# A change to a kernel

A Trainium2 kernel in raw Bass. Each change is traced through the code before it is run; then its result is given, and at the end why.

## The inputs

The reference program's inputs, by name, type and shape:

~~~text
x: float32 [8, 512, 256]
ctx_768: float32 [8, 64, 192]
L0_xattn_ln1_w: float32 [256]
L0_xattn_ln1_b: float32 [256]
L0_xattn_ln2_w: float32 [192]
L0_xattn_ln2_b: float32 [192]
L0_xattn_ln3_w: float32 [256]
L0_xattn_ln3_b: float32 [256]
L0_xattn_Wq: float32 [256, 256]
L0_xattn_Wkv: float32 [192, 512]
L0_xattn_Wproj: float32 [256, 256]
L0_xattn_bproj: float32 [256]
L0_xattn_W1: float32 [256, 1024]
L0_xattn_b1: float32 [1024]
L0_xattn_W2: float32 [1024, 256]
L0_xattn_b2: float32 [256]
L1_xattn_Wq1: float32 [256, 1024]
L1_xattn_Wk1: float32 [256, 1024]
L1_xattn_Wv1: float32 [256, 1024]
L1_xattn_Wo1: float32 [1024, 256]
L1_xattn_bo1: float32 [256]
L1_xattn_Wq2: float32 [256, 1024]
L1_xattn_Wk2: float32 [192, 1024]
L1_xattn_Wv2: float32 [192, 1024]
L1_xattn_Wo2: float32 [1024, 256]
L1_xattn_bo2: float32 [256]
L1_xattn_Wp: float32 [256, 2048]
L1_xattn_bp: float32 [2048]
L1_xattn_Wf: float32 [1024, 256]
L1_xattn_bf: float32 [256]
L1_xattn_g1: float32 [256]
L1_xattn_b1: float32 [256]
L1_xattn_g2: float32 [256]
L1_xattn_b2: float32 [256]
L1_xattn_g3: float32 [256]
L1_xattn_b3: float32 [256]
~~~

## The kernel

This version passes the check below. Parts that the changes do not touch are left out, as marked.

~~~python
import numpy as np
import concourse.bass as bass
from concourse import mybir
from concourse.alu_op_type import AluOpType as ALU
from contextlib import ExitStack
from dataclasses import dataclass
FP = mybir.dt.float32
FR = mybir.dt.float32r
ACT = mybir.ActivationFunctionType
AX = mybir.AxisListType
NB, NT, C, CC, NK, FF = 8, 512, 256, 192, 64, 1024
EPS = 1e-5
# ... lines 13 to 16 left out
NR, NF, NALL = 20480, 3616, 29064
# ... lines 18 to 21 left out
        self.sem, self.base, self.step = sem, base, step
# ... lines 23 to 31 left out
class Engine:
    def __init__(self, eng):
        self.eng, self.passed = eng, {}
    def wait_ge(self, event, i):
        value = event(i)
        if i < 0 or self.passed.get(event.sem.name, 0) >= value:
            return
        self.passed[event.sem.name] = value
        self.eng.wait_ge(event.sem, value)
@dataclass
class Job:
    key: str
    hi: object
    lo: object
# ... lines 46 to 52 left out
def shaped(a, off, dims):
    v = a[:, off:off + int(np.prod(dims))]
    names = "abcd"[:len(dims)]
    if len(dims) > 1:
        v = v.rearrange("p (" + " ".join(names) + ") -> p " + " ".join(names), **dict(zip(names, dims)))
    return v
class Area:
    def __init__(self, a, size, base=0):
        self.a, self.size, self.at = a, size, base
    def take(self, *dims):
        off = self.at
        self.at += int(np.prod(dims))
        assert self.at <= self.size, (self.at, self.size)
        return shaped(self.a, off, dims)
    def pair(self, *dims):
        return self.take(*dims), self.take(*dims)
def f32(ap):
    return ap.bitcast(FP)
def flat(v):
    return v.rearrange("p a b -> p (a b)")
def build(nc, x, ctx_in, par, con, bias, wts, out):
    es = ExitStack()
    with es:
        R = es.enter_context(nc.sbuf_tensor("R", [128, NR], FR))
        F = es.enter_context(nc.sbuf_tensor("F", [128, NF], FP))
        PS = es.enter_context(nc.psum_tensor("PS", [128, 4096], FP))
        xs = nc.dram_tensor("xs", [NB, NT, C], FP, kind="Internal").ap()
# ... lines 80 to 85 stand in the diff
                sems[name] = es.enter_context(nc.semaphore(name))
                counts[name] = 0
            e = Event(sems[name], counts[name], step)
            counts[name] += step * count
            return e
        def steps(name):
            return Steps(es.enter_context(nc.semaphore(name)))
        pe, act, dve = Engine(nc.tensor), Engine(nc.scalar), Engine(nc.vector)
        pool, sp = Engine(nc.gpsimd), Engine(nc.sync)
        dve_step, pool_step = steps("dve_step"), steps("pool_step")
        def bank(i, n=1):
            return PS[:, 512 * i:512 * (i + n)]
# ... lines 98 to 105 left out
        def act_copy(o, i, **k):
            return nc.scalar.activation(o, i, ACT.Identity, **k)
        def pool_copy(o, i):
            return nc.gpsimd.tensor_scalar(o, i, 1.0, 1.0, ALU.mult, ALU.mult)
        def dve_rest(o, i, hi):
            return nc.vector.tensor_tensor(o, i, f32(hi), ALU.subtract)
        def pool_rest(o, i, hi):
            return nc.gpsimd.tensor_tensor(o, i, f32(hi), ALU.subtract)
        ra, fa = Area(R, NR), Area(F, NF)
        ident, prm = fa.take(128), fa.take(NPAR)
        ve, rstd, mhalf = fa.take(4), fa.take(4), fa.take(4)
        stt, mv = fa.take(4, 6), fa.take(4, 2)
        X0 = [fa.take(4, C) for _ in range(2)]
        brow = fa.take(C)
        mx4, sm4, rc4 = fa.take(16), fa.take(16), [fa.take(16) for _ in range(2)]
        shift = fa.take(4)
        xt = fa.take(4, C)
        xf = xt.rearrange("p a b -> p (a b)").rearrange("p (a b) -> p a b", a=2)
        ns = [ra.pair(2, NT) for _ in range(2)]
        slot = [ra.take(4096) for _ in range(4)]
# ... lines 126 to 156 left out
        def sp_load(st, b, src):
            i = x_at(st, b)
            sp.wait_ge(x_out[i], store_no[st, b] - 1)
            if st:
                sp.wait_ge(x_out[x_at(BEFORE[st], b)], store_no[BEFORE[st], b])
            nc.sync.dma_start(xbuf(st, b), view(src, b)).then_inc(x_in[i].sem, 16)
        def sp_store(st, b, dst, added, n):
            sp.wait_ge(added, n)
            nc.sync.dma_start(view(dst, b), xbuf(st, b)).then_inc(x_out[x_at(st, b)].sem, 16)
        def sp_bias(i):
            sp.wait_ge(x_bias, 8 * i - 1)
# ... lines 168 to 194 left out
        def ln_scale_act(k, src):
            act.wait_ge(ln_shift, k - 1)
            act.wait_ge(ln_nl, k - 1)
            for q in range(4):
                m = act_copy(xt[:, q, :], src[:, q, :], scale=rstd[:, q:q + 1], bias=shift[:, q:q + 1])
# ... lines 200 to 204 left out
        def ln_add(queue, st, b):
            xv = xbuf(st, b)
            queue.wait_ge(ln_unit, 1 + 8 * st + b)
            queue.wait_ge(bias_in, st)
            queue.eng.tensor_tensor(xv, xv, brow.unsqueeze(1).to_broadcast([128, 4, C]), ALU.add
# ... lines 210 to 214 left out
        def ln_affine(k, wcol, bcol, b0):
            act.wait_ge(ln_tr, k)
            for h in range(2):
                act_copy(xf[:, h, :], bank(b0 + h), scale=prm[:, wcol + h:wcol + h + 1],
                         bias=prm[:, bcol + h:bcol + h + 1]).then_inc(ln_aff.sem, 1)
        def ln_split_dve(k, b):
# ... lines 221 to 223 left out
            dve_rest(ns[b % 2][1], xf, ns[b % 2][0]).then_inc(ln_nl.sem, 1)
        def ln_split_pool(k, to):
            pool.wait_ge(ln_aff, 2 * k + 1)
            pool_copy(to[0], xf).then_inc(ln_nh.sem, 1)
            pool.wait_ge(ln_nh, k)
            pool_rest(to[1], xf, to[0]).then_inc(ln_nl.sem, 1)
        def place(key):
            at = {"w1": 1, "w2": 2, "q1": 0, "k1": 3, "v1": 1, "o1": 2, "q2": 0, "k2": 3, "v2": 1, "o2": 2}
            if key in ("p", "f"):
                return {"p": p_w, "f": f_w}[key]
            if key in at:
                i, off, n = at[key], 0, 2048
                dims = (8, C) if key in ("w2", "o1", "q2", "o2") else (2, 1024)
# ... lines 237 to 239 left out
            return shaped(slot[i], off, dims), shaped(slot[i], off + n, dims)
        every, n_port, n_rest = [], [0] * 8, [0, 0]
        def jobs_of(keys, stage, pool_share=3):
            jobs, ports = [], stage.shape[1] // 512
            for key in keys:
                hi, lo = place(key)
                rows, cols = wts[key].shape
                for k in range((rows + 127) // 128):
                    n = min(128, rows - 128 * k)
                    for c0 in range(0, cols, 512):
                        c1 = min(cols, c0 + 512)
                        i, by_pool = len(jobs) % ports, len(jobs) % pool_share == 0
                        jobs.append(Job(key, hi[0:n, k, c0:c1], lo[0:n, k, c0:c1], wts[key][128 * k:128 * k + n, c0:c1],
# ... lines 253 to 258 left out
        def wait_weights(queue, *keys):
            for job in every:
                if job.key in keys:
                    queue.wait_ge(w_lo_pool if job.by_pool else w_lo_dve, job.rest)
        def sp_weight(jobs, i):
# ... lines 264 to 266 left out
            if before:
                sp.wait_ge(w_lo_pool if before[-1].by_pool else w_lo_dve, before[-1].rest)
            nc.sync.dma_start(jobs[i].stage, jobs[i].src).then_inc(w_in[jobs[i].port].sem, 16)
        def dve_weight(job):
            dve.wait_ge(w_in[job.port], job.load)
            nc.vector.tensor_copy(job.hi, job.stage).then_inc(w_hi.sem, 1)
            dve_weight_rest(job)
        def act_weight(job):
            act.wait_ge(w_in[job.port], job.load)
            act_copy(job.hi, job.stage).then_inc(w_hi.sem, 1)
        def dve_weight_rest(job):
            if not job.by_pool:
                dve.wait_ge(w_hi, job.number)
                dve_rest(job.lo, job.stage, job.hi).then_inc(w_lo_dve.sem, 1)
        def pool_weight(job):
            if job.by_pool:
                pool.wait_ge(w_hi, job.number)
                pool_rest(job.lo, job.stage, job.hi).then_inc(w_lo_pool.sem, 1)
        def ok(v, n):
# ... lines 286 to 296 stand in the diff
                KT, Q1 = ra.take(2, 2, NT), ra.pair(2, NT)
                VB = [ra.take(1168) for _ in range(2)]
                PT1 = ra.pair(8, 256)
                OT1 = ra.pair(512)
                h1 = [ra.pair(NT) for _ in range(3)]
                ns1 = [ra.pair(2, NT) for _ in range(2)]
                stage1 = fa.take(3 * 1024)
                E1 = [stage1[:, 1024 * i:1024 * i + 1024] for i in range(3)]
                X1 = [X0[0], *(fa.take(4, C) for _ in range(3)), X0[1]]
                w12_stage = fa.take(3 * 512)
                hf1 = [w12_stage[:, 512 * i:512 * i + 512] for i in range(3)]
                brow1 = fa.take(C)
                kd_b = [shaped(slot[3], 2048 * i, (2, 2, NT)) for i in range(2)]
        with nc.sbuf_tensor("R3", [128, 24576], FR) as r, nc.sbuf_tensor("F3", [128, NALL - 24576], FP) as g:
            ra, fa = Area(r, 24576), Area(g, NALL - 24576)
            ka, kb, qa, qb = [[[ra.take(NT) for _ in range(2)] for _ in range(2)] for _ in range(4)]
            v3_s = [ra.pair(4, 2, 192) for _ in range(2)]
            p3_at = ra.at
            P3 = ra.pair(4, 2 * NT)
            o3_s = [ra.pair(NT) for _ in range(2)]
            wk = fa.take(6 * 512)
            pst3 = [wk[:, 1024 * i:1024 * i + 1024] for i in range(2)]
            OA, OB = wk[:, 2048:2560], wk[:, 2560:3072]
            RS3 = fa.take(NT)
            M3 = fa.take(4, 128)
            SQ3, SR3 = [fa.take(8) for _ in range(2)], [fa.take(8) for _ in range(2)]
        with (nc.sbuf_tensor("R4", [128, p3_at], FR) as r, nc.sbuf_tensor("F4", [128, 6144], FP) as g,
              nc.sbuf_tensor("R5", [128, 4096], FR) as r2, nc.sbuf_tensor("F5", [128, 2048], FP) as g2,
              nc.sbuf_tensor("R6", [128, 2048], FR) as r3, nc.sbuf_tensor("F6", [128, NALL - p3_at - 14336], FP) as g3):
            ra, fa = Area(r, p3_at), Area(g, 6144)
            p_w, f_w = ra.pair(2, 2 * FF), ra.pair(8, C)
            h4 = [ra.pair(NT) for _ in range(2)]
            E4, X4_own = [fa.take(1024) for _ in range(3)], [fa.take(4, C) for _ in range(3)]
            X4 = [X0[1], *X4_own, X0[0]]
            ra = Area(r2, 4096)
            PT = ra.pair(8, 128)
            ns4 = [ra.pair(2, NT), Area(r3, 2048).pair(2, NT)]
            w4_stage = Area(g2, 2048).take(2048)
            hf4, gf4 = [[w4_stage[:, 1024 * i + 512 * k:1024 * i + 512 * k + 512] for k in range(2)] for i in range(2)]
            brow4 = Area(g3, NALL - p3_at - 14336).take(C)
            g_b = [shaped(slot[i], 0, (8, 2, 2, 128)) for i in (0, 3)]
            vw_b = [shaped(slot[i], 0, (8, 2, 256)) for i in (1, 2)]
        XB = {0: X1, 2: [X0[1], X0[0]], 3: X4}
        g0 = jobs_of(("k2", "q2", "v2", "o2"), stage5)
        g1 = jobs_of(("kv", "q", "proj"), stage1)
        g2 = jobs_of(("w1", "w2"), w12_stage, 1)
        g3 = jobs_of(("k1", "q1", "v1"), stage1, 2)
        g4 = jobs_of(("o1",), wk[:, 2048:3072])
        g5 = jobs_of(("p", "f"), w4_stage)
        W5k, W5q, W5v, W5o = place("k2"), place("q2"), place("v2"), place("o2")
        head = (slice(0, 64), slice(64, 128))
        ctx_at = event("ctx_in", 1, 16)
        ctx_tr, ctx_hi, ctx_lo = event("ctx_tr", 2), event("ctx_hi", 2), event("ctx_lo", 2)
        vb_zero = event("v_zero", 1)
        yn_hi, yn_lo = event("yn_hi", 2), event("yn_lo", 2)
# ... lines 352 to 360 stand in the diff
            nc.sync.dma_start(xt[:, :, 0:CC], ctx_in.rearrange("b s c -> (b s) c").rearrange("(q p) c -> p q c", p=128)
                              ).then_inc(ctx_at.sem, 16)
            for i in range(8):
                sp_weight(g0, i)
            sp_load(0, 0, x)
            for i in range(8, len(g0)):
                sp_weight(g0, i)
            sp_bias(0)
            sp.wait_ge(w_hi, g0[-1].number)
            for i in range(6):
                sp_weight(g1, i)
            for b in range(1, 5):
                sp_load(0, b, x)
# ... lines 374 to 383 stand in the diff
                pe.wait_ge(ctx_at, 0)
                transposes(bank(k), xt, k, n).then_inc(ctx_tr.sem, 1)
            pe.wait_ge(ln_unit, 0)
            for k, n in ((0, 128), (1, 64)):
                m = transposes(bank(6 + k), xt, k, n)
            m.then_inc(ln_tr.sem, 1)
            for s in range(9):
                p = s - 1
                if s < 8:
                    pe.wait_ge(ctx_lo, 1)
                    pe.wait_ge(kt5_lo, s - 1)
                    wait_weights(pe, "k2")
# ... lines 396 to 398 left out
                    m.then_inc(kt5_mm.sem, 1)
                    pe.wait_ge(vt5_lo, s - 1)
                    wait_weights(pe, "v2")
                    for k, n in ((0, 128), (1, 64)):
                        m = mm3(bank(1), [v[0:n, k, 128 * s:128 * s + 128] for v in W5v], [v[0:n, k, :] for v in cT],
                                k == 0, k == 1)
                    m.then_inc(vt5_mm.sem, 1)
                if s == 0:
                    ln_transpose(1, 4)
                if p >= 0:
                    pe.wait_ge(kt5_lo, p)
# ... lines 410 to 415 stand in the diff
                                m = nc.tensor.matmul(bank(2 + 2 * k + a), W5q[wx][rows, p, 128 * k:128 * k + 128],
                                                     kt5[p % 2][kx][rows, :], start=wx + kx == 0, stop=wx == 1)
                        m.then_inc(g5_mm.sem, 1)
                    pe.wait_ge(vt5_lo, p)
                    wait_weights(pe, "o2")
# ... lines 421 to 434 stand in the diff
            for k, n in ((0, 128), (1, 64)):
                act.wait_ge(ctx_tr, k)
                act_copy(cT[0][0:n, k, :], bank(k)[0:n, :]).then_inc(ctx_hi.sem, 1)
            for job in g0[:4]:
                act_weight(job)
            act.wait_ge(ln_tr, 0)
            for to, done in ((xf, ln_aff), (yn[0], yn_hi)):
                for k, n in ((0, 128), (1, 64)):
                    act_copy(to[0:n, k, :], bank(6 + k)[0:n, :], scale=prm[0:n, P_LN2W + k:P_LN2W + k + 1],
                             bias=prm[0:n, P_LN2B + k:P_LN2B + k + 1]).then_inc(done.sem, 1)
            for job in g0[4:16]:
# ... lines 446 to 450 left out
            for s in range(9):
                p = s - 1
                if s < 8:
                    act.wait_ge(kt5_mm, s)
                    act.wait_ge(g5_mm, 2 * (s - 2) + 1)
                    act_copy(kt5[s % 2][0], bank(0)).then_inc(kt5_hi.sem, 1)
                    act.wait_ge(vt5_mm, s)
                    act.wait_ge(vw5_mm, 4 * (s - 2) + 3)
                    act.wait_ge(vb_zero, 0)
                    for rows in head:
                        m = act_copy(vb5[s % 2][0][rows, :, rows], bank(1)[rows, :].rearrange("p (b s) -> p b s", b=NB))
                    m.then_inc(vt5_hi.sem, 1)
# ... lines 463 to 475 stand in the diff
            ln_stats(cx, CC)
            for k, n in ((0, 128), (1, 64)):
                dve.wait_ge(ctx_hi, k)
                dve_rest(cT[1][0:n, k, :], bank(k)[0:n, :], cT[0][0:n, k, :]).then_inc(ctx_lo.sem, 1)
            dve.wait_ge(ctx_tr, 1)
            ln_scale(0, cx, CC)
            for job in g0[:4]:
                dve_weight_rest(job)
            ln_x_stats(0, 0)
            for k, n in ((0, 128), (1, 64)):
                dve.wait_ge(ln_aff, k)
                dve.wait_ge(yn_hi, k)
                dve_rest(yn[1][0:n, k, :], xf[0:n, k, :], yn[0][0:n, k, :]).then_inc(yn_lo.sem, 1)
# ... lines 489 to 491 left out
            for s in range(9):
                p = s - 1
                if s < 8:
                    dve.wait_ge(kt5_hi, s)
                    dve_rest(kt5[s % 2][1], bank(0), kt5[s % 2][0]).then_inc(kt5_lo.sem, 1)
                    dve.wait_ge(vt5_hi, s)
                    for rows in head:
                        m = dve_rest(vb5[s % 2][1][rows, :, rows], bank(1)[rows, :].rearrange("p (b s) -> p b s", b=NB),
                                     vb5[s % 2][0][rows, :, rows])
                    m.then_inc(vt5_lo.sem, 1)
                if s == 0:
# ... lines 503 to 514 stand in the diff
                nc.gpsimd.memset(f32(v[0]), 0.0)
                m = nc.gpsimd.memset(f32(v[1]), 0.0)
            m.then_inc(vb_zero.sem, 1)
            ln_pool_rstd(0)
            for job in g0[:4]:
                pool_weight(job)
            ln_pool_rstd(1)
            for job in g0[4:]:
                pool_weight(job)
            ln_add(pool, 0, 0)
        def after_products(queue):
            for i in range(2):
                queue.wait_ge(g5_out[i], 3)
                queue.wait_ge(vw5_out[i], 3)
# ... lines 529 to 558 left out
        def sp_attention0():
# ... lines 560 to 564 left out
            sp.wait_ge(kt_lo, 1)
            sp.wait_ge(k0_zero, 0)
            keys(0)
            keys(1)
            sp.wait_ge(w_hi, g1[-1].number)
            for i in range(3):
                sp_weight(g2, i)
            for i in loop0:
                b = i // 4
                if i == 2:
                    sp.wait_ge(x_bias, 0)
# ... lines 576 to 579 left out
                if i % 4 == 0 and 0 < b < NB - 1:
                    sp.wait_ge(sc0_mm, i - 1)
# ... lines 582 to 588 left out
                if i == N0 + 2:
                    sp.wait_ge(t0_mm, 2 * N0 - 1)
# ... lines 591 to 597 left out
        def pe_attention0():
# ... lines 599 to 671 left out
            for g in range(2):
                pe.wait_ge(yn_lo, 1)
                pe.wait_ge(g5_dve, 7)
# ... lines 675 to 717 left out
        def act_attention0():
            def query(b):
                for g in range(2):
                    act.wait_ge(q0_mm, 2 * b + g)
                    act.wait_ge(sc0_mm, 4 * b - 1)
                    act_copy(Q1[0][:, g, :], bank(g)).then_inc(q0_hi.sem, 1)
            def value(b):
# ... lines 725 to 727 left out
                for a in range(2):
                    for g in range(2):
                        to, src = values_at(VB[0], a, g)
                        m = act_copy(to, src)
                m.then_inc(v0_hi.sem, 1)
            def turned(c, half):
                act.wait_ge(t0_mm, 2 * c + half)
                act.wait_ge(av0_mm, c // 2 - 1)
                act_copy(turned0_at(PT1[0], c, half), quarter(bank(turn_bank[half]))).then_inc(t0_hi.sem, 1)
# ... lines 737 to 743 left out
            act.wait_ge(g5_mm, 15)
            for job in g1:
                act_weight(job)
            for g in range(2):
                act.wait_ge(kt_mm, g)
                act_copy(KT[:, 0, g, :], bank(4 + g)).then_inc(kt_hi.sem, 1)
            query(0)
            value(0)
            for i in loop0:
# ... lines 753 to 775 left out
                if i % 2 == 1 and ok((i - 3) // 2, 2 * NB):
# ... lines 777 to 779 left out
                    act_copy(OT1[0], bank(3)).then_inc(o0_hi.sem, 1)
# ... lines 781 to 789 left out
        def dve_attention0():
            def heads(v):
                return v.rearrange("p (h s) -> p h s", h=16)
            def query(b):
                for g in range(2):
                    dve.wait_ge(q0_hi, 2 * b + g)
                    dve_rest(Q1[1][:, g, :], bank(g), Q1[0][:, g, :]).then_inc(q0_lo.sem, 1)
            def value(b):
                dve.wait_ge(v0_hi, b)
                for a in range(2):
                    for g in range(2):
                        to, src = values_at(VB[1], a, g)
                        m = dve_rest(to, src, values_at(VB[0], a, g)[0])
                m.then_inc(v0_lo.sem, 1)
            def turned(c, half):
                dve.wait_ge(t0_hi, 2 * c + half)
                dve_rest(turned0_at(PT1[1], c, half), quarter(bank(turn_bank[half])), turned0_at(PT1[0], c, half)).then_inc(t0_lo.sem, 1)
# ... lines 807 to 821 left out
            def rests(n):
                dve.wait_ge(h_hi, n)
                dve_rest(h1[n % 3][1], hf1[n % 3], h1[n % 3][0]).then_inc(h_lo.sem, 1)
            for job in g1:
                dve_weight_rest(job)
            for g in range(2):
                dve.wait_ge(kt_hi, g)
                dve_rest(KT[:, 1, g, :], bank(4 + g), KT[:, 0, g, :]).then_inc(kt_lo.sem, 1)
            query(0)
            value(0)
            for i in loop0:
# ... lines 833 to 861 left out
                if i % 2 == 1 and ok((i - 3) // 2, 2 * NB):
                    dve.wait_ge(o0_hi, (i - 3) // 2)
                    dve_rest(OT1[1], bank(3), OT1[0]).then_inc(o0_lo.sem, 1)
# ... lines 865 to 883 left out
        def pool_attention0():
# ... lines 885 to 893 left out
            pool.wait_ge(vw5_mm, 31)
# ... lines 895 to 930 left out
        def after_attention0(queue):
            queue.wait_ge(down_mm, NM - 1)
            queue.wait_ge(gelu, NM - 1)
            queue.wait_ge(w_lo_dve, [j.rest for j in g3 if not j.by_pool][-1])
            queue.wait_ge(w_lo_pool, [j.rest for j in g3 if j.by_pool][-1])
            queue.wait_ge(h_lo, NM - 1)
            for b in (6, 7):
                queue.wait_ge(x_out[x_at(0, b)], store_no[0, b])
# ... lines 939 to 945 left out
        k3_hi, k3_dup, k3_lo = event("k_hi", 2 * N3), event("k_set", 2 * N3), event("k_lo", 2 * N3)
        k3_clear, k3_zero = event("k_clear", 2), event("k_zero", 2)
        v3_mm, v3_hi, v3_lo = event("v_mm", N3), event("v_hi", N3), event("v_lo", N3)
        b3_mm, b3_max = event("b_mm", 4 * N3), event("b_max", 4 * N3)
        nm3_mm, nm3_neg = event("nm_mm", N3), event("nm_neg", N3)
        c3_mm, e3 = event("c_mm", 4 * N3), event("exp", 4 * N3)
        p3_hi, p3_lo = event("p_hi", 4 * N3), event("p_lo", 4 * N3)
        d3_mm, d3_sum, d3_out = event("d_mm", 4 * N3), event("d_sum", N3), event("d_out", N3)
        rec3, mul3, o3_hi, o3_lo = event("rec", N3), event("o_mul", N3), event("o_hi", N3), event("o_lo", N3)
        o3_mm, o3_add = event("o_mm", N3), event("x_add", N3)
        sum3 = [event(f"sum_in{i}", N3, 16) for i in range(2)]
# ... lines 957 to 973 stand in the diff
            act.wait_ge(v_in[b % 2], b // 2)
# ... lines 975 to 986 stand in the diff
            return 2 * ((e - 1) // 2)
        def out3_bank(e, half):
            return (4, 5)[half] if e == N3 - 1 else (2, 7)[half]
        def sp_attention1():
            sp_weight(g4, 0)
            sp_weight(g4, 1)
            ahead = sp_attention2()
            for s in loop3:
                d = s - 1
                b, p = divmod(max(s, 0), 8)
                for j in range(4):
                    if ok(d - 1, N3) and j == 0:
                        k, i = (d - 1) % 2, (d - 1) // 2
                        sp.wait_ge(rec3, d - 1)
                        nc.sync.dma_start(sd[k][0:1024].rearrange("(p k) -> p k", k=8), SR3[k]).then_inc(out3[k].sem, 16)
                        sp.wait_ge(out3[k], i)
                        sp.wait_ge(mul3, d - 2)
# ... lines 1004 to 1006 left out
                    if ok(d, N3) and j == 3:
                        sp.wait_ge(d3_sum, d)
                        sp.wait_ge(rec3, d - 2)
# ... lines 1010 to 1017 left out
                    at = tail3(s, j)
                    if at == 0:
                        sp.wait_ge(qk_mm, 2 * N3 - 1)
                        sp_keys(0)
                        sp.wait_ge(v3_mm, N3 - 1)
                        sp_values(0)
                    for _ in range(early4.get(at, 0)):
# ... lines 1025 to 1029 left out
            for _ in ahead:
                pass
        def pe_attention1():
# ... lines 1033 to 1100 left out
            for s in loop3:
# ... lines 1102 to 1104 left out
                for j in range(4):
# ... lines 1106 to 1150 left out
                    for _ in range(early4.get(tail3(s, j), 0)):
# ... lines 1152 to 1155 left out
            for _ in ahead:
                pass
        def act_attention1():
            def project(u, n):
                i, src = u % 2, bank(2 + n)
                act.wait_ge(qk_mm, 2 * u + n)
                if n == 0:
                    act.wait_ge(c3_mm, 4 * (u - 2) + 3)
                    for h in range(2):
                        act_copy(qa[i][h][top, :], src[64 * h:64 * h + 64, :])
                        act_copy(qa[i][h][low, :], src[64 * h:64 * h + 64, :]).then_inc(q3_hi.sem, 1)
                else:
                    for h in range(2):
                        act_copy(ka[i][h][top, :], src[64 * h:64 * h + 64, :]).then_inc(k3_hi.sem, 1)
# ... lines 1170 to 1175 left out
            for s in loop3:
                t, u, d = s, s + 1, s - 1
                b, p = divmod(max(t, 0), 8)
                for j in range(4):
# ... lines 1180 to 1185 left out
                    if ok(u, N3) and j == 1:
# ... lines 1187 to 1192 left out
                        for c in range(2):
                            m = act_copy(v3_s[g % 2][0][:, tt, :, 128 * c:128 * c + 64], src[:, :, :, 64 * c:64 * c + 64])
                        m.then_inc(v3_hi.sem, 1)
                    if ok(d, N3) and j == 3:
                        act.wait_ge(d3_mm, 4 * d + 3)
                        act.wait_ge(sum3[(d - 1) % 2], 2 * ((d - 1) // 2) + 1)
                        wait_weights(act, "o1")
                        act_copy(OB[64:65, :], bank(4)[64:65, :])
                        act_copy(OB[0:1, :], bank(5)[0:1, :]).then_inc(d3_sum.sem, 1)
                        act.wait_ge(o3_lo, d - 1)
                        act_copy(OA[0:64, :], bank(4)[0:64, :])
                        act_copy(OA[64:128, :], bank(5)[64:128, :]).then_inc(d3_out.sem, 1)
                    if ok(u, N3) and j == 3:
                        act.wait_ge(nm3_mm, u)
                        act.wait_ge(c3_mm, 4 * (u - 2) + 3)
                        act.wait_ge(k3_clear, u % 2)
# ... lines 1209 to 1217 stand in the diff
                        ln_affine(18 + b, *((P_G1, P_B1) if b + 1 < NB else (P_G2, P_B2)), 6)
            for _ in ahead:
                pass
        def dve_attention1():
            def project(u, n):
                i, src = u % 2, bank(2 + n)
                for h in range(2):
                    hs = src[64 * h:64 * h + 64, :]
                    if n == 0:
                        dve.wait_ge(q3_hi, 2 * u + h)
                        nc.vector.tensor_tensor(qb[i][h][top, :], hs, f32(qa[i][h])[top, :], ALU.subtract
# ... lines 1229 to 1242 left out
            def rests(n):
                if 0 <= n < 4 * N3:
                    dve.wait_ge(p3_hi, n)
                    dve_rest(P3[1][:, n % 4, :], pst3[n % 2], P3[0][:, n % 4, :]).then_inc(p3_lo.sem, 1)
# ... lines 1247 to 1253 left out
            for s in loop3:
# ... lines 1255 to 1257 left out
                for j in range(4):
# ... lines 1259 to 1271 left out
                    if ok(u, N3) and j == 1:
# ... lines 1273 to 1276 left out
                        for c in range(2):
                            cs = slice(128 * c, 128 * c + 64)
                            m = dve_rest(s_[1][:, tt, :, cs], src[:, :, :, 64 * c:64 * c + 64], s_[0][:, tt, :, cs])
# ... lines 1280 to 1299 left out
                    for _ in range(early4.get(tail3(s, j), 0)):
# ... lines 1301 to 1305 left out
            for _ in ahead:
                pass
        def pool_attention1():
# ... lines 1309 to 1314 left out
            for s in loop3:
# ... lines 1316 to 1318 left out
                for j in range(4):
# ... lines 1320 to 1326 left out
                        pool.wait_ge(d3_out, f)
                        nc.gpsimd.tensor_tensor(OA, OA, RS3, ALU.mult).then_inc(mul3.sem, 1)
                        pool.wait_ge(mul3, f)
                        pool.wait_ge(o3_mm, 2 * ((f - 2) // 2) + 1)
                        pool_copy(o3_s[f % 2][0], OA).then_inc(o3_hi.sem, 1)
                        pool.wait_ge(o3_hi, f)
                        pool_rest(o3_s[f % 2][1], OA, o3_s[f % 2][0]).then_inc(o3_lo.sem, 1)
                    if ok(t, N3):
                        pool.wait_ge(e3, 4 * t + j)
                        pool.wait_ge(d3_mm, 4 * (t - 1) + j)
                        pool_copy(P3[0][:, j, :], pst3[j % 2]).then_inc(p3_hi.sem, 1)
# ... lines 1338 to 1347 stand in the diff
                        ln_split_pool(18 + b, ns[(b + 1) % 2])
                    if more and j == 0 and p == 4:
                        ln_pool_rstd(18 + b)
                if more and p == 4:
# ... lines 1352 to 1358 stand in the diff
        t4_mm, t4_hi, t4_lo = event("t_mm", 2 * N4), event("t_hi", 2 * N4), event("t_lo", 2 * N4)
        o4_mm, o4_add = event("out_mm", N4), event("out_add", N4)
        up4_mm, gelu4, gate4 = event("up_mm", 2 * NM), event("gelu", NM), event("gate", NM)
        h4_hi, h4_lo, down4_mm = event("h_hi", NM), event("h_lo", NM), event("down_mm", NM)
        res4 = event("res", 2 * NB)
        norm4, number4 = {}, {("x", 0): 25}
        for i in loop4:
            kind = "x" if i % 4 == 0 and i > 0 or i == 2 else "g" if i % 4 == 2 and i >= 6 else None
            b = i // 4 + 1 if kind == "x" else (i - 6) // 4
            if kind and b < NB:
                norm4[i] = kind, b, 25 + len(number4)
                number4[kind, b] = 25 + len(number4)
# ... lines 1371 to 1384 stand in the diff
            sp_keys(1)
            for i in loop4:
                b = i // 4
                if i == 2:
                    sp.wait_ge(p3_lo, 4 * N3 - 1)
                    for k in range(4):
                        sp_weight(g5, k)
                    sp_load(3, 2, xs)
                if i == 4:
                    sp.wait_ge(o3_mm, N3 - 1)
                    sp_values(1)
                    sp.wait_ge(x_bias, 24)
                    nc.sync.dma_start(brow4, bias[4].partition_broadcast(128)).then_inc(bias_in.sem, 16)
                if i % 4 == 1 and 0 < b < NB - 2:
                    sp_load(3, b + 2, xs)
                if 2 <= i < LAG:
                    for k in range(3 * i - 2, 3 * i + 1):
                        sp_weight(g5, k)
                if i % 4 == 0 and 0 < b < NB - 1:
                    sp.wait_ge(sc_mm, i - 1)
                    sp_keys(b + 1)
# ... lines 1406 to 1412 stand in the diff
                sp.wait_ge(x_out[x_at(3, b)], store_no[3, b])
        def pe_attention2():
            def turn(c, half):
                pe.wait_ge(p4_mul, c)
                pe.wait_ge(t4_lo, 2 * c + half - 1)
                for k in range(4):
                    pr = 4 * half + k
                    m = nc.tensor.transpose(bank(2)[:, 128 * k:128 * k + 128], E4[c % 3][:, 128 * pr:128 * pr + 128], ident)
                m.then_inc(t4_mm.sem, 1)
# ... lines 1422 to 1428 stand in the diff
                if c - 1 in norm4 and c - 1 >= LAG:
                    pe.wait_ge(ln_aff, 2 * norm4[c - 1][2] + 1)
                for half in range(2):
                    o = bank(half).rearrange("p (a s) -> p a s", a=4)
                    for k in range(2):
                        m = mm3(o, [v[:, k, 128 * q:128 * q + 128] for v in ns[b % 2]],
                                [g_b[b % 2][:, 4 * half:4 * half + 4, hl, k, :] for hl in range(2)], k == 0, k == 1)
                m.then_inc(sc_mm.sem, 1)
# ... lines 1437 to 1443 stand in the diff
                            pr == 0, pr == 7)
                m.then_inc(o4_mm.sem, 1)
            def up(n):
                b, m_ = divmod(n, 8)
                pe.wait_ge(ln_nl, number4["g", b])
                wait_weights(pe, "p")
                for g in (1, 0):
                    pe.wait_ge(gelu4 if g else gate4, n - 1)
                    c0 = FF * g + 128 * m_
                    for k in range(2):
                        m = mm3(bank(4 + g), [v[:, k, c0:c0 + 128] for v in p_w], [v[:, k, :] for v in ns4[b % 2]],
# ... lines 1455 to 1468 left out
            for i in loop4:
                c, n = i - 2, 2 * (i - LAG)
                if i == 2:
                    pe.wait_ge(o3_add, N3 - 3)
                if ok(c, N4):
                    turn(c, 0)
                if ok(i, N4):
                    scores(i)
                if ok(c, N4):
# ... lines 1478 to 1482 left out
                if ok(c, N4):
                    output(c)
                if i in norm4:
                    if i >= LAG:
                        pe.wait_ge(sc_sub, min(i, N4 - 1))
# ... lines 1488 to 1493 left out
        def act_attention2():
            def turned(c, half):
                act.wait_ge(t4_mm, 2 * c + half)
                act.wait_ge(o4_mm, c - 1)
                act_copy(flat(PT[0][:, 4 * half:4 * half + 4, :]), bank(2)).then_inc(t4_hi.sem, 1)
            def gelus(n):
# ... lines 1500 to 1502 left out
                act.wait_ge(w_lo_pool, [j.rest for j in g5 if j.by_pool][-1])
                act.wait_ge(w_lo_dve, [j.rest for j in g5 if not j.by_pool][-1])
                nc.scalar.activation(gf4[n % 2], bank(5), ACT.Gelu, bias=prm[:, P_FBP + 8 + m_:P_FBP + 9 + m_]
                                     ).then_inc(gelu4.sem, 1)
            for i in loop4:
                c, n = i - 2, 2 * (i - LAG)
                if i == 2:
                    act.wait_ge(d3_mm, 4 * N3 - 1)
                if ok(c, N4):
# ... lines 1512 to 1515 left out
                if ok(i, N4):
# ... lines 1517 to 1520 left out
                for kind, b, half in products_at(i):
                    (act_keys if kind == "k" else act_values)(b, half)
                if i in norm4:
                    kind, _, k = norm4[i]
# ... lines 1525 to 1528 left out
        def dve_attention2():
            def heads(v):
                return v.rearrange("p (h s) -> p h s", h=16)
            def turned(c, half):
                dve.wait_ge(t4_hi, 2 * c + half)
                dve_rest(flat(PT[1][:, 4 * half:4 * half + 4, :]), bank(2), flat(PT[0][:, 4 * half:4 * half + 4, :])
# ... lines 1535 to 1558 left out
            def rests(n):
                dve.wait_ge(h4_hi, n)
                dve_rest(h4[n % 2][1], hf4[n % 2], h4[n % 2][0]).then_inc(h4_lo.sem, 1)
            for i in loop4:
                c, n = i - 2, 2 * (i - LAG)
                if ok(c, N4):
# ... lines 1565 to 1567 left out
                if ok(i - 1, N4):
                    sums(i - 1)
                if ok(i, N4):
                    largest(i)
                if ok(c, N4):
                    turned(c, 1)
                if ok(i, N4):
# ... lines 1575 to 1590 left out
                if ok(c, N4):
# ... lines 1592 to 1608 left out
        def pool_attention2():
# ... lines 1610 to 1613 left out
            for i in loop4:
                n = 2 * (i - LAG)
# ... lines 1616 to 1622 left out
                if ok(i - 1, N4):
# ... lines 1624 to 1631 left out
                for kind, b, half in products_at(i):
                    (pool_keys if kind == "k" else pool_values)(b, half)
# ... lines 1634 to 1652 left out
        def _(e):
            sp_products()
            sp_attention0()
            after_attention0(sp)
            sp_attention1()
        @block.tensor
        def _(e):
# ... lines 1660 to 1664 left out
        def _(e):
# ... lines 1666 to 1670 left out
        def _(e):
# ... lines 1672 to 1676 left out
        def _(e):
# ... lines 1678 to 1681 left out
_W = {"kv": "L0_xattn_Wkv", "q": "L0_xattn_Wq", "proj": "L0_xattn_Wproj", "w1": "L0_xattn_W1",
      "w2": "L0_xattn_W2", "q1": "L1_xattn_Wq1", "k1": "L1_xattn_Wk1", "v1": "L1_xattn_Wv1",
      "o1": "L1_xattn_Wo1", "q2": "L1_xattn_Wq2", "k2": "L1_xattn_Wk2", "v2": "L1_xattn_Wv2",
      "o2": "L1_xattn_Wo2", "p": "L1_xattn_Wp", "f": "L1_xattn_Wf"}
# ... lines 1686 to 1694 left out
def kernel(**inputs):
# ... lines 1696 to 1703 left out
    for k, name in _W.items():
        arrays["w_" + k] = np.ascontiguousarray(a[name].T if k == "q2" else a[name])
    t = {k: nc.dram_tensor("in_" + k, v.shape, mybir.dt.from_np(v.dtype), kind="ExternalInput").ap()
         for k, v in arrays.items()}
    out = nc.dram_tensor("out_0", (NB, NT, C), FP, kind="ExternalOutput").ap()
# ... lines 1709 to 1711 left out
~~~

## The check

Each version is built for the chip and then run in the instruction-level simulator with its race detector on. The run must end, and the outputs must be finite and agree with the reference within bounds. A version can fail by a data race, a semaphore race, a deadlock, NaN or inf, wrong values, a read of memory that it has not written, or a refusal by the build. The simulator fills memory that was never written with NaN and refuses most reads of bytes that still belong to an earlier tile.

## Change 1, to the kernel above

~~~diff
--- before.py
+++ after.py
@@ -80,6 +80,8 @@
         sd = nc.dram_tensor("sd", [4, 4096], FP, kind="Internal").ap()
         gd = nc.dram_tensor("gd", [NB, 128, 8, 256], FP, kind="Internal").ap()
         vd = nc.dram_tensor("vd", [NB, 128, 8, 256], FP, kind="Internal").ap()
+        gd2 = nc.dram_tensor("gd2", [2, 128, 8, 2, 256], FP, kind="Internal").ap()
+        vd2 = nc.dram_tensor("vd2", [2, 128, 8, 2, 256], FP, kind="Internal").ap()
         sems, counts = {}, {}
         def event(name, count, step=1):
             if name not in sems:
@@ -286,11 +288,14 @@
             return 0 <= v < n
         with nc.sbuf_tensor("Y", [128, 2048], FR) as y:
             yn = Area(y, 2048).pair(2, NT)
-            with nc.sbuf_tensor("R0", [128, 6528], FR) as r, nc.sbuf_tensor("F0", [128, 12288], FP) as g:
-                ra, fa = Area(r, 6528), Area(g, 12288)
+            with nc.sbuf_tensor("R0", [128, 6528], FR) as r, nc.sbuf_tensor("F0", [128, 6144], FP) as g:
+                ra, fa = Area(r, 6528), Area(g, 6144)
                 kt5, vb5 = [ra.pair(NT) for _ in range(2)], [ra.pair(8, 128) for _ in range(2)]
-                gs5, vs5 = [fa.take(8, 256) for _ in range(2)], [fa.take(8, 256) for _ in range(2)]
-                stage5 = fa.take(8 * 512)
+                gs5, vs5 = [fa.take(6, 256) for _ in range(2)], [fa.take(6, 256) for _ in range(2)]
+                with nc.sbuf_tensor("S0", [128, 4096], FP) as stage5_at:
+                    stage5 = Area(stage5_at, 4096).take(4096)
+                with nc.sbuf_tensor("S1", [128, 4096], FR) as split5:
+                    gr5, vr5 = [[shaped(split5, 2048 * k + 1024 * i, (2, 2, 256)) for i in range(2)] for k in range(2)]
                 cT = ns[1]
             with nc.sbuf_tensor("R1", [128, 18816], FR) as r, nc.sbuf_tensor("F1", [128, 8200], FP) as g:
                 ra, fa = Area(r, 18816), Area(g, 8200)
@@ -352,9 +357,10 @@
         kt5_mm, kt5_hi, kt5_lo = event("kt_mm", 8), event("kt_hi", 8), event("kt_lo", 8)
         vt5_mm, vt5_hi, vt5_lo = event("v_mm", 8), event("v_hi", 8), event("v_lo", 8)
         g5_mm, g5_act, g5_dve = event("g_mm", 16), event("g_act", 8), event("g_dve", 8)
+        g5_hi, g5_lo, vw5_hi = event("g_hi", 16), event("g_lo", 16), event("vw_hi", 8)
         vw5_mm, vw5_act, vw5_dve = event("vw_mm", 32), event("vw_act", 16), event("vw_dve", 16)
-        g5_out = [event(f"g_out{i}", 4, 16) for i in range(2)]
-        vw5_out = [event(f"vw_out{i}", 4, 16) for i in range(2)]
+        g5_out = [event(f"g_out{i}", 4, 32) for i in range(2)]
+        vw5_out = [event(f"vw_out{i}", 4, 32) for i in range(2)]
         def sp_products():
             nc.sync.dma_start(ident, con[:, K_ID:K_ID + 128]).then_inc(par_in.sem, 16)
             nc.sync.dma_start(prm, par).then_inc(par_in.sem, 16)
@@ -374,10 +380,13 @@
             for p in range(8):
                 sp.wait_ge(g5_act, p)
                 sp.wait_ge(g5_dve, p)
-                nc.sync.dma_start(gd[:, :, p, :].rearrange("b p w -> p b w"), gs5[p % 2]).then_inc(g5_out[p % 2].sem, 16)
+                nc.sync.dma_start(gd[2:, :, p, :].rearrange("b p w -> p b w"), gs5[p % 2]).then_inc(g5_out[p % 2].sem, 16)
+                sp.wait_ge(g5_lo, 2 * p + 1)
+                nc.sync.dma_start(gd2[:, :, p].rearrange("b p h w -> p b h w"), f32(gr5[p % 2])).then_inc(g5_out[p % 2].sem, 16)
                 sp.wait_ge(vw5_act, 2 * p + 1)
                 sp.wait_ge(vw5_dve, 2 * p + 1)
-                nc.sync.dma_start(vd[:, :, p, :].rearrange("b p w -> p b w"), vs5[p % 2]).then_inc(vw5_out[p % 2].sem, 16)
+                nc.sync.dma_start(vd[2:, :, p, :].rearrange("b p w -> p b w"), vs5[p % 2]).then_inc(vw5_out[p % 2].sem, 16)
+                nc.sync.dma_start(vd2[:, :, p].rearrange("b p h w -> p b h w"), f32(vr5[p % 2])).then_inc(vw5_out[p % 2].sem, 16)
         def pe_products():
             for k, n in ((0, 128), (1, 64)):
                 pe.wait_ge(par_in, 1)
@@ -410,6 +419,7 @@
                     wait_weights(pe, "q2")
                     for k in range(2):
                         pe.wait_ge(g5_dve if k else g5_act, p - 1)
+                        pe.wait_ge(g5_lo, 2 * p - 2 + k)
                         pe.wait_ge(ln_aff, 3)
                         for wx, kx in ((0, 0), (0, 1), (1, 0)):
                             for a, rows in enumerate(head):
@@ -421,14 +431,16 @@
                     for i in range(4):
                         pe.wait_ge(vw5_dve if i % 2 else vw5_act, 2 * p + i // 2 - 1)
                         pe.wait_ge(yn_hi, 1)
-                        for b in (2 * i, 2 * i + 1):
+                        for b in (2 * vw5_pair(i), 2 * vw5_pair(i) + 1):
                             m = mm3(bank(6 + i % 2)[:, 256 * (b % 2):256 * (b % 2) + 256], [v[:, b, :] for v in vb5[p % 2]],
                                     [v[:, p, :] for v in W5o], True, True)
                         m.then_inc(vw5_mm.sem, 1)
         def g5_view(v, k):
             return v.rearrange("p b (k a s) -> p k a b s", k=2, a=2)[:, k]
-        def g5_bank(k):
-            return bank(2 + 2 * k, 2).rearrange("p (a b s) -> p a b s", a=2, b=NB)
+        def g5_bank(k, lo=2, hi=NB):
+            return bank(2 + 2 * k, 2).rearrange("p (a b s) -> p a b s", a=2, b=NB)[:, :, lo:hi, :]
+        def vw5_pair(i):
+            return (i + 1) % 4
         def vw5_bank(i):
             return bank(6 + i % 2).rearrange("p (b c) -> p b c", b=2)
         def act_products():
@@ -463,13 +475,19 @@
                 if s == 0:
                     ln_affine(1, P_LN1W, P_LN1B, 4)
                 if p >= 0:
+                    wait_weights(act, "k2", "q2", "v2", "o2")
                     act.wait_ge(g5_out[p % 2], p // 2 - 1)
                     act.wait_ge(g5_mm, 2 * p)
                     act_copy(g5_view(gs5[p % 2], 0), g5_bank(0)).then_inc(g5_act.sem, 1)
+                    act_copy(g5_view(gr5[p % 2][:, :, 0, :], 0), g5_bank(0, 0, 2)).then_inc(g5_hi.sem, 1)
+                    act.wait_ge(g5_mm, 2 * p + 1)
+                    act_copy(g5_view(gr5[p % 2][:, :, 0, :], 1), g5_bank(1, 0, 2)).then_inc(g5_hi.sem, 1)
                     act.wait_ge(vw5_out[p % 2], p // 2 - 1)
                     for i in (0, 2):
                         act.wait_ge(vw5_mm, 4 * p + i)
                         act_copy(vs5[p % 2][:, 2 * i:2 * i + 2, :], vw5_bank(i)).then_inc(vw5_act.sem, 1)
+                    act.wait_ge(vw5_mm, 4 * p + 3)
+                    act_copy(vr5[p % 2][:, :, 0, :], vw5_bank(3)).then_inc(vw5_hi.sem, 1)
         def dve_products():
             cx = xt[:, :, 0:CC]
             dve.wait_ge(ctx_at, 0)
@@ -503,12 +521,17 @@
                     ln_split_dve(1, 0)
                 if p >= 0:
                     dve.wait_ge(g5_out[p % 2], p // 2 - 1)
-                    dve.wait_ge(g5_mm, 2 * p + 1)
-                    nc.vector.tensor_copy(g5_view(gs5[p % 2], 1), g5_bank(1)).then_inc(g5_dve.sem, 1)
+                    for k in range(2):
+                        dve.wait_ge(g5_hi, 2 * p + k)
+                        if k == 1:
+                            nc.vector.tensor_copy(g5_view(gs5[p % 2], 1), g5_bank(1)).then_inc(g5_dve.sem, 1)
+                        hi, lo = [g5_view(gr5[p % 2][:, :, h, :], k) for h in range(2)]
+                        dve_rest(lo, g5_bank(k, 0, 2), hi).then_inc(g5_lo.sem, 1)
                     dve.wait_ge(vw5_out[p % 2], p // 2 - 1)
-                    for i in (1, 3):
-                        dve.wait_ge(vw5_mm, 4 * p + i)
-                        nc.vector.tensor_copy(vs5[p % 2][:, 2 * i:2 * i + 2, :], vw5_bank(i)).then_inc(vw5_dve.sem, 1)
+                    dve.wait_ge(vw5_mm, 4 * p + 1)
+                    nc.vector.tensor_copy(vs5[p % 2][:, 2:4, :], vw5_bank(1)).then_inc(vw5_dve.sem, 1)
+                    dve.wait_ge(vw5_hi, p)
+                    dve_rest(vr5[p % 2][:, :, 1, :], vw5_bank(3), vr5[p % 2][:, :, 0, :]).then_inc(vw5_dve.sem, 1)
         def pool_products():
             nc.gpsimd.memset(mhalf, -0.5).then_inc(mhalf_set.sem, 1)
             for v in vb5:
@@ -957,17 +980,34 @@
         out3 = [event(f"rec_out{i}", N3 // 2, 16) for i in range(2)]
         in3 = [event(f"rec_in{i}", N3, 16) for i in range(2)]
         g_in, v_in = [[event(f"{n}_in{i}", NB // 2, 16) for i in range(2)] for n in ("g", "v")]
-        g_hi, g_lo, vw_hi, vw_lo = [event(n, 2 * NB) for n in ("g_hi", "g_lo", "vw_hi", "vw_lo")]
+        g_hi, g_lo, vw_hi, vw_lo = [event(n, 2 * NB - 4) for n in ("g_hi", "g_lo", "vw_hi", "vw_lo")]
         def sp_keys(b):
-            nc.sync.dma_start(f32(g_b[b % 2])[:, :, 1, :, :].rearrange("p a k w -> p a (k w)"), gd[b]).then_inc(g_in[b % 2].sem, 16)
+            to = f32(g_b[b % 2]).rearrange("p a h k w -> p a h (k w)")
+            if b < 2:
+                nc.sync.dma_start(to, gd2[b]).then_inc(g_in[b].sem, 16)
+            else:
+                nc.sync.dma_start(to[:, :, 1, :], gd[b]).then_inc(g_in[b % 2].sem, 16)
         def sp_values(b):
-            nc.sync.dma_start(f32(vw_b[b % 2])[:, :, 1, :], vd[b]).then_inc(v_in[b % 2].sem, 16)
+            if b < 2:
+                nc.sync.dma_start(f32(vw_b[b]), vd2[b]).then_inc(v_in[b].sem, 16)
+            else:
+                nc.sync.dma_start(f32(vw_b[b % 2])[:, :, 1, :], vd[b]).then_inc(v_in[b % 2].sem, 16)
+        def wait_keys(queue, b):
+            if b < 2:
+                queue.wait_ge(g_in[b], 0)
+            else:
+                queue.wait_ge(g_lo, 2 * b - 3)
+        def wait_values(queue, b):
+            if b < 2:
+                queue.wait_ge(v_in[b], 0)
+            else:
+                queue.wait_ge(vw_lo, 2 * b - 3)
         def act_keys(b, half):
             act.wait_ge(g_in[b % 2], b // 2)
             v = g_b[b % 2][:, 4 * half:4 * half + 4]
             act_copy(v[:, :, 0], f32(v)[:, :, 1]).then_inc(g_hi.sem, 1)
         def pool_keys(b, half):
-            pool.wait_ge(g_hi, 2 * b + half)
+            pool.wait_ge(g_hi, 2 * b - 4 + half)
             v = g_b[b % 2][:, 4 * half:4 * half + 4]
             pool_rest(v[:, :, 1], f32(v)[:, :, 1], v[:, :, 0]).then_inc(g_lo.sem, 1)
         def act_values(b, half):
@@ -975,12 +1015,12 @@
             v = vw_b[b % 2][:, 4 * half:4 * half + 4]
             act_copy(v[:, :, 0], f32(v)[:, :, 1]).then_inc(vw_hi.sem, 1)
         def pool_values(b, half):
-            pool.wait_ge(vw_hi, 2 * b + half)
+            pool.wait_ge(vw_hi, 2 * b - 4 + half)
             v = vw_b[b % 2][:, 4 * half:4 * half + 4]
             pool_rest(v[:, :, 1], f32(v)[:, :, 1], v[:, :, 0]).then_inc(vw_lo.sem, 1)
         def tail3(s, j):
             return 4 * (s - (N3 - 1)) + j - 1
-        early4 = {6: 1, 8: 3}
+        early4, early4_pool = {6: 1, 8: 3}, {6: 1, 8: 2, 9: 1}
         def after3(b):
             return (2, b + 1) if b + 1 < NB else (3, 0)
         def last_o3(e):
@@ -1209,9 +1249,6 @@
                         for h in range(2):
                             m = act_copy(qb[u % 2][h][64:65, :], bank(6)[64 * h:64 * h + 1, :], scale=-1.0)
                         m.then_inc(nm3_neg.sem, 1)
-                    if tail3(s, j) == 4:
-                        act_keys(0, 0)
-                        act_keys(0, 1)
                     for _ in range(early4.get(tail3(s, j), 0)):
                         next(ahead)
                     if j == 2 and ok(t, N3) and p == 6:
@@ -1338,10 +1375,7 @@
                     if s == 0:
                         for job in g4[2 * j:2 * j + 2]:
                             pool_weight(job)
-                    if tail3(s, j) == 4:
-                        pool_keys(0, 0)
-                        pool_keys(0, 1)
-                    for _ in range(early4.get(tail3(s, j), 0)):
+                    for _ in range(early4_pool.get(tail3(s, j), 0)):
                         next(ahead)
                     if j == 2 and more and p == 6:
                         pool.wait_ge(v3_mm, 8 * (b - 1) + 7)
@@ -1352,7 +1386,7 @@
                     ln_add(pool, *after3(b))
             for _ in ahead:
                 pass
-        N4, LAG = 4 * NB, 8
+        N4, LAG = 4 * NB, 7
         loop4 = range(N4 + LAG + 1)
         sc_mm, sc_max, sc_sub = event("sc_mm", N4), event("sc_max", N4), event("sc_sub", N4)
         e4, s4, rec4, p4_mul = event("exp", N4), event("sum", N4), event("rec", N4), event("p_mul", N4)
@@ -1371,14 +1405,10 @@
         def norm_bank(i):
             return 6 if i < LAG else 0
         def products_at(i):
-            if i == 1:
-                return [("k", 1, 0), ("v", 0, 0), ("v", 0, 1)]
-            if i in (3, 4, 5):
-                return [[], [("v", 1, 0)], [("v", 1, 1), ("k", 2, 0)]][i - 3]
             kind, b = ("k", i // 4 + 1) if i % 4 in (1, 2) else ("v", (i + 1) // 4)
-            return [(kind, b, int(i % 4 in (0, 2)))] if 1 < i and b < NB else []
+            return [(kind, b, int(i % 4 in (0, 2)))] if 2 <= b < NB else []
         def weights_at(i):
-            return g5[3 * i - 6:3 * i - 3] if 2 <= i < LAG else []
+            return g5[3 * i - 5 if i > 2 else 0:3 * i - 2] if 2 <= i < LAG else []
         def sp_attention2():
             sp.wait_ge(d3_mm, 4 * N3 - 1)
             sp_load(3, 1, xs)
@@ -1406,7 +1436,7 @@
                 if i % 4 == 2 and 0 < b < NB - 1:
                     sp.wait_ge(o4_mm, 4 * b - 1)
                     sp_values(b + 1)
-                if i % 4 == 0 and i >= LAG + 4:
+                if (i - LAG) % 4 == 0 and i >= LAG + 4:
                     sp_store(3, (i - LAG - 4) // 4, out, res4, 2 * ((i - LAG - 4) // 4) + 1)
                 yield i
             for b in range(3, NB):
@@ -1422,7 +1452,7 @@
             def scores(c):
                 b, q = divmod(c, 4)
                 pe.wait_ge(ln_nl, number4["x", b])
-                pe.wait_ge(g_lo, 2 * b + 1)
+                wait_keys(pe, b)
                 pe.wait_ge(sc_sub, c - 1)
                 if c == 0:
                     pe.wait_ge(e3, 4 * N3 - 1)
@@ -1437,7 +1467,7 @@
             def output(c):
                 b = c // 4
                 pe.wait_ge(t4_lo, 2 * c + 1)
-                pe.wait_ge(vw_lo, 2 * b + 1)
+                wait_values(pe, b)
                 pe.wait_ge(o4_add, c - 1)
                 for pr in range(8):
                     m = mm3(bank(3)[:, 0:256], [v[:, pr, :] for v in PT], [vw_b[b % 2][:, pr, hl, :] for hl in range(2)],
~~~

### Trace

1. The hunks in order.
 - DRAM: `gd2`, `vd2` added.
 - Products SBUF: `F0` halves to 6144 words. `gs5`/`vs5` take 6 batches. `stage5` moves to `S0`, and `gr5`/`vr5` live in `S1`.
 - Events: `g5_hi`, `g5_lo`, `vw5_hi` reuse the names g_hi, g_lo, vw_hi. `g5_out`/`vw5_out` step by 32.
 - SP stores: four DMAs per p.
 - PE: extra `g5_lo` wait, `vw5_pair` rotation.
 - ACT and DVE: hi/lo split of batches 0 and 1 from banks 2-5 and 7.
 - Attention 2 loads: `sp_keys`, `sp_values`, `wait_keys`, `wait_values`, indices shifted by 4.
 - Tail of attention 1: early products removed, `early4_pool` added.
 - `LAG` 8 to 7, `products_at`, `weights_at`, store condition.

2. Space. Relative to the end of `Y`, `R0` is 0..6528 and `F0` is 6528..12672. `S0` is closed before `S1` opens, so both occupy 12672..16768. `gs5` and `vs5` use 4·1536 = 6144 words, exactly `F0`. `gr5`/`vr5` offsets are 0, 1024, 2048, 3072, each 1024 words, inside 4096. `F1` starts at 18816, so the early `g1` loads into `stage1` touch none of this.

3. Does ACT overwrite weight staging through `gr5`? Before its first such write it runs `wait_weights(act, "k2", "q2", "v2", "o2")`. Every job of `g0` has a rest, which waits `w_hi`, which waits the load. All readers are therefore finished. DVE writes the lo halves only after `g5_hi`, hence after that wait. A hang here would need a rest issued behind this wait. Pool does all of `g0` before its end, and the DVE loop over s prints no weight work, so its rests precede it. Closed.

4. Banks 2-5 for p=0. ACT reads banks 2,3 twice and increments `g5_hi` to 1. DVE waits it and reads 2,3 while ACT moves to 4,5 after `g5_mm` 1. DVE at k=1 waits `g5_hi` 2p+1, after which ACT goes to bank 6. The copy for `gs5` half 1 sits behind the same wait. PE for p=1 waits `g5_act` 0 and `g5_lo` 0 for k=0, then `g5_dve` 0 and `g5_lo` 1 for k=1. At p=0 the indices are -2 and -1, so no wait is issued. No two engines share a bank.

5. Bank 7. Pairs: i=0 gives batches 2,3; i=1 gives 4,5; i=2 gives 6,7; i=3 gives 0,1. Targets `vs5` 0:2, 2:4, 4:6 match `vd[2:]`, and `vr5` gets 0,1. PE at i=3 waits `vw5_dve` 2p, the DVE copy of i=1. ACT then reads bank 7 after `vw5_mm` 4p+3, DVE after `vw5_hi` p, and PE's next i=1 waits `vw5_dve` 2p+1. Ordered.

6. After p=7, `pe.wait_ge(g5_dve, 7)` guards banks 4,5 for KT, yet DVE now reads them once more after that increment. Is this a PSUM race? PE at p=7, i=3 already waited `vw5_dve` index 14, the DVE copy issued behind `g5_lo` 15. The PSUM page of the Trainium skill states that the VectorE queue is strict FIFO and that an engine-attached update fires on completion. The last rest of banks 4,5 is finished, as is the one of banks 2,3. The suspicion fails.

7. Stores. `g5_out[0]` receives 16+16 at p=0; ACT and DVE wait for 32 before p=2 writes, and p=2's DMAs come only after those writes. Intermediate counts from another p cannot fill a wait. SP waits `g5_lo` 2p+1 before the `gr5` store and `vw5_dve` 2p+1 before the `vr5` store. Shapes are (128,2,2,256) on both sides. `after_products` waits index 3, now 128, covering both DMAs. Its callers are left out. The later `PT1` at 6432..10528 now overlaps some `vs5`; that helper waits both sets. `ns1` at 14624..18720 now overlaps `gr5`/`vr5`; its data should follow from PT1 products, though its writers' lines are left out.

8. Operand legality. The new DVE subtracts take one PSUM input and one SBUF input, with at most three free dimensions, and output float32r words. ACT writes hi to SBUF. DMAs use float32 views on both sides, so no cast occurs. Some printed rests already have three free dimensions.

9. Shared names. g_lo gets 16 from DVE, then 12 from Pool with base 16; g_hi 16 then 12; vw_hi 8 then 12. Batches 2..7 give 12. `wait_keys` at b=2 asks index 1, at b=7 index 11. Pool waits 2b-4+half, 0..11. The product phase waits precede the stores, which precede the reloads of later phases. No ambiguous increment.

10. Loads for b<2. `sp_keys(0)` now fills both h halves of slot 0 after `qk_mm` 2·N3-1; `sp_values(0)` follows `v3_mm` N3-1; slot 2 follows `o3_mm` N3-1; slot 3 follows the same projections. PE waits `g_in[b]` 0 or `v_in[b]` 0 directly. Those reach 16 only by the one DMA, since `sp_keys(2)` waits `sc_mm` 3. `gd`/`vd` batches 0,1 are never read. The layout (8,2,256) matches h between a and k.

11. `products_at`: i=5,6 keys of 2; i=7,8 values of 2; i=9,10 keys of 3. SP issues keys 2 at i=4 and values 2 at i=6. The last keys, b=7, come at i=25,26; `scores(28)` needs them. Good.

12. `weights_at`: `g5` has 8+8 = 16 jobs. i=2 gives 0..3, i=3 gives 4..6, then 7..9, 10..12, 13..15 at i=6. SP loads 0..6 at i=2, 7..9 at i=3 and 13..15 at i=5. SP at i=3 waits rests of jobs 3,4,5: Pool step 2, DVE step 3. Job 6, Pool's in the delayed step 3, is needed by SP only for load 10 at i=4. `early4_pool` makes no cycle there. Indices above 15 at i=6 were reached by the passing code's larger range too, so the left-out guard handles them.

13. `LAG`=7. `norm4` holds 2,4,6,8,...; none is 7, so `norm_bank` is unchanged. `up(0)` moves to i=7, one step after norm g0 at i=6, and waits `ln_nl`. Gelu writes to `w4_stage` wait the last rests. Stores fall at i=11,15,..,39, giving b=0..7, and the loop ends at 39. The load of b=5 at i=13 needs the store at i=11. At i=11 engines need `sp_values(3)`, issued at i=10. Whether Pool or DVE splits the norm before step 7's gate work is in left-out lines; `scores` waiting `ln_aff` one step later fits a split inside step i.

14. The riskiest new access is DVE's last rest of banks 4,5 against the KT matmuls, closed by `vw5_dve` 14 on PE; next is `S1` over `S0`, closed by `wait_weights` on ACT. The remaining doubt is in hidden attention 2 lines with `LAG` odd. The forecast is a pass.

Verdict before the run: it passes the check (chance of passing: 83 in 100).

### Result

The version passed the check. It also gave the right result on a Trainium2 chip.

## Why change 1 passed

A near version failed with a data race:

~~~text
RaceCondition: Single-core race (core 0)
WRITE(R1) without proper synchronization with prior op READ(F0) that updates g_out0 to 112, but this WRITE only waited on g_out0 >= 96. The prior op is SDMA packets on HWDGE queue of SP (qSPDynamicHW) engines 0,1,2,3,4,5,6,7,8,9,10,11,12,13,14,15 (#63 on engine 0).
Prior Instruction I-164 :  SP DMACopy wait:S[g_dve]>=7 out=[dt.float32@gd_set+525824:[[2048, 128], [262144, 6], [1, 256]]] in=[dt.float32@F0_set:[[6144, 128], [256, 6], [1, 256]]] queue=qSPDynamicHW mode=Copy oob_is_err=True cce_op=AluOpType.bypass single_packet=False ant_dge_precooked=True  update:S[g_out0]+=16
[cut]
~~~

From that version to this one:

~~~diff
--- before.py
+++ after.py
@@ -289,6 +289,6 @@
         with nc.sbuf_tensor("Y", [128, 2048], FR) as y:
             yn = Area(y, 2048).pair(2, NT)
-            with nc.sbuf_tensor("R0", [128, 6144], FR) as r, nc.sbuf_tensor("F0", [128, 6144], FP) as g:
-                ra, fa = Area(r, 6144), Area(g, 6144)
+            with nc.sbuf_tensor("R0", [128, 6528], FR) as r, nc.sbuf_tensor("F0", [128, 6144], FP) as g:
+                ra, fa = Area(r, 6528), Area(g, 6144)
                 kt5, vb5 = [ra.pair(NT) for _ in range(2)], [ra.pair(8, 128) for _ in range(2)]
                 gs5, vs5 = [fa.take(6, 256) for _ in range(2)], [fa.take(6, 256) for _ in range(2)]
~~~

The easiest place to break is the reuse of `F0` by the arrays of `R1`. `kt5` and `vb5` need 2048 + 4096 = 6144 words, but `R0` reserves 6528. In `R1`, `KT` and `Q1` end at 4096 and the two `VB` areas at 4096 + 2·1168 = 6432. With `nc.sbuf_tensor("R0", [128, 6528], FR)`, `gs5[0]` begins at 6528, past all of `VB`.

The near version began `F0` at 6144, so `VB[1]`, 5264..6432, shared 288 words with `gs5[0]`. Its message shows I-164 reading `F0` from offset 0, six batches of 256: the `gs5[0]` store at p=6, which raises g_out0 from 96 to 112. The conflicting write to `R1` had waited only for 96, the value that `wait_ge(g5_out[p % 2], p // 2 - 1)` asks at p=6. That write is likely Pool's memset of `VB[1]`; the message cuts its name.

The rule, from the message, is that a writer must be properly synchronized with the DMA that still reads those bytes. The 384 spare words remove the overlap instead, as they did in the passing kernel. `PT1`, at 6432..10528, still covers `gs5`, so it needs the full 128. `after_products` waits for that, though its callers are left out.

The trace in hindsight. The forecast was right, but the deciding place was missed. Step 2 put `F0` at 6528 without asking why `R0` exceeds its 6144 words, and never set it against the end of `VB` at 6432. Step 7 compared later arrays, naming `PT1` over `vs5` but not over `gs5` (6528..9600), and gave no word on `VB`. Steps 4, 5 and 6 on the banks hold, and so do the counts of steps 9 to 13. Steps 3, 7, 12 and 13 rested partly on left-out lines: DVE's weight work, the callers of `after_products` and the writers of `ns1`, the guard in `sp_weight`, and the norm split. The pass settles those doubts for this schedule in the simulator; the separate chip run gave the right result.

To carry over. When scratch areas are resized and a later phase reuses their SBUF, compare each DMA source's new offset with the end of every later array whose writer waits for less than that DMA's last increment; a reservation larger than its contents may be what keeps them apart.
